# A change to a kernel

A Trainium2 kernel in raw Bass. Each change is traced through the code before it is run; then its result is given, and at the end why.

## The inputs

From the reference program:

~~~python
kernel_name = 'mk_xattn_ffn_d4_seqx_r8_612d60'
~~~

The reference program's inputs, by name, type and shape:

~~~text
x: float32 [8, 128, 128]
ctx_1024: float32 [8, 128, 128]
L0_xattn_wq_w: float32 [128, 128]
L0_xattn_wq_b: float32 [128]
L0_xattn_wk_w: float32 [128, 128]
L0_xattn_wk_b: float32 [128]
L0_xattn_wv_w: float32 [128, 128]
L0_xattn_wv_b: float32 [128]
L0_xattn_wo_w: float32 [128, 128]
L0_xattn_wo_b: float32 [128]
L0_ffn_Wg: float32 [128, 8]
L0_ffn_gamma: float32 [8, 128]
L0_ffn_beta: float32 [8, 128]
L0_ffn_W1: float32 [8, 128, 512]
L0_ffn_b1: float32 [8, 512]
L0_ffn_W2: float32 [8, 512, 128]
L0_ffn_b2: float32 [8, 128]
L1_xattn_Wk: float32 [128, 128]
L1_xattn_bk: float32 [128]
L1_xattn_Wv: float32 [128, 128]
L1_xattn_bv: float32 [128]
L1_xattn_Wq: float32 [16, 128, 128]
L1_xattn_bq: float32 [16, 128]
L1_xattn_Wo: float32 [2048, 128]
L1_xattn_bo: float32 [128]
L1_xattn_Wg: float32 [128, 512]
L1_xattn_bg: float32 [512]
L1_xattn_Wl: float32 [128, 512]
L1_xattn_bl: float32 [512]
L1_xattn_Wm: float32 [512, 128]
L1_xattn_bm: float32 [128]
L1_xattn_g1: float32 [128]
L1_xattn_b1: float32 [128]
L1_xattn_g2: float32 [128]
L1_xattn_b2: float32 [128]
L1_ffn_Wg: float32 [128, 16]
L1_ffn_bg: float32 [16]
L1_ffn_bias: float32 [16]
L1_ffn_W1: float32 [16, 128, 256]
L1_ffn_b1: float32 [16, 256]
L1_ffn_W2: float32 [16, 256, 128]
L1_ffn_b2: float32 [16, 128]
L2_xattn_Wq: float32 [128, 128]
L2_xattn_bq: float32 [128]
L2_xattn_Wk: float32 [128, 128]
L2_xattn_bk: float32 [128]
L2_xattn_Wv: float32 [128, 128]
L2_xattn_bv: float32 [128]
L2_xattn_Wo: float32 [128, 128]
L2_xattn_bo: float32 [128]
L2_ffn_router_w: float32 [8, 128]
L2_ffn_w_gate: float32 [8, 128, 512]
L2_ffn_w_up: float32 [8, 128, 512]
L2_ffn_w_down: float32 [8, 512, 128]
L3_xattn_w_sim: float32 [384]
L3_xattn_b_sim: float32 [1]
L3_xattn_W_qv: float32 [512, 128]
L3_xattn_b_qv: float32 [128]
L3_ffn_router_w: float32 [8, 128]
L3_ffn_router_b: float32 [8]
L3_ffn_w1: float32 [8, 128, 512]
L3_ffn_b1: float32 [8, 512]
L3_ffn_w2: float32 [8, 512, 128]
L3_ffn_b2: float32 [8, 128]
L3_ffn_gamma: float32 [128]
L3_ffn_beta: float32 [128]
~~~

## The kernel

This version passes the check below. Parts that the changes do not touch are left out, as marked.

~~~python
import concourse.bass as bass
from concourse import mybir
from contextlib import ExitStack
NB, P, D = 8, 128, 128
T = NB * P
H = 16
DH = D // H
E0, F0 = 8, 512
E1, F1 = 16, 256
E2, F2 = 8, 512
F3 = 512
FM = 512
# ... lines 13 to 17 left out
    at = 0
# ... lines 19 to 37 left out
def pipelined(eng, order, groups, iterations, close):
    for stage, n, back in stages(order, groups, True, False):
        stage(0, n)
    close()
    if iterations > 1:
        with eng.Fori(1, iterations) as it:
            for stage, n, back in stages(order, groups, True, True):
                stage(it - back, n)
            close()
    for stage, n, back in stages(order, groups, False, True):
        stage(iterations - 1, n)
    close()
class Steps:
    def __init__(self, eng, sem):
        self.eng, self.sem, self.n = eng, sem, 0
    def one(self):
        self.n += 1
        return 1
    def close(self):
        if self.n:
            self.eng.wait_ge(self.sem, self.n)
            self.eng.sem_inc(self.sem, -self.n)
            self.n = 0
def build(nc, x_in, ctx_in, ctxT_in, cols_in, rows_in, sq_in, w0_in, w1q_in, w1o_in, w1m_in, w1_in,
# ... lines 62 to 69 left out
    with ctx:
        def sb(name, shape, dt=F32):
            return ctx.enter_context(nc.sbuf_tensor(name, shape, dt))
        def sem(name):
            return ctx.enter_context(nc.semaphore(name))
        x = sb("x_tok", [P, NB, D])
        xn = sb("xn_tok", [P, NB, D])
        xnT = sb("xn_feat", [D, T])
        ctxT = sb("ctx_feat", [D, T])
        kT = sb("keys_feat", [D, T])
        qT = sb("queries_feat", [D, T])
        iv = sb("values_ctx", [P, NB, D])
        mv = sb("values_state", [P, NB, D])
        xm = iv
        ctx_tok = mv
        att = sb("att_tok", [P, NB, D])
# ... lines 86 to 104 left out
        qh = part(0, t=P)
        qmk = part(2, t=P)
# ... lines 107 to 121 left out
        in_hi = sb("input_hi", [D, 2, T], F32R)
# ... lines 123 to 126 left out
        wq1 = sb("wq1", [D, H, D])
        wo1 = sb("wo1", [D, H, D])
        headsT_hi, headsT_lo, headsT_hi32 = h_hi[:, 4:6, :], h_lo[:, 4:6, :], h_hi32[:, 4:6, :]
        wq_hi = (in_hi[:, 1, :], w_hi[:, 1, :])
        wq_lo = (in_lo[:, 1, :], w_lo[:, 1, :])
        wo_hi = (w2_hi[:, :, :].rearrange("p a t -> p (a t)"), h_hi[:, 6:8, :].rearrange("p a t -> p (a t)"))
        wo_lo = (w2_lo[:, :, :].rearrange("p a t -> p (a t)"), h_lo[:, 6:8, :].rearrange("p a t -> p (a t)"))
# ... lines 134 to 140 left out
        ones = sb("ones", [P, 1])
        neg_half = sb("neg_half", [P, NB])
        expert_no = sb("expert_number", [P, E1])
        stats = sb("stats", [P, NB, 6])
        mean_var = sb("mean_var", [P, NB, 2])
        var_eps = sb("var_eps", [P, NB])
        rstd = sb("rstd", [P, NB])
# ... lines 148 to 180 left out
        def col(name, i=0, n=1):
            at = COLS[name][0] + i
            return cols[:, bass.ds(at, n)] if not isinstance(at, int) else cols[:, at:at + n]
        def row(name):
            at, n = ROWS[name]
            return rows[:, at:at + n]
        def row_b(name):
            return row(name)[:, None, :].broadcast_to([P, NB, D])
        def w(name, i=0, n=None):
            at, size = SQS[name]
            return sq[:, at + i:at + i + (n or size)]
        banks = [ctx.enter_context(nc.psum_tensor(f"banks{i}", [P, 2, 512], F32)) for i in range(4)]
        bank = [banks[i // 2][:, i % 2, :] for i in range(8)]
        def b4(i):
            return bank[i][:, :].rearrange("p (a b) -> p a b", a=4)
# ... lines 196 to 214 left out
        var_ready = sem("var_ready")
        rstd_ready = sem("rstd_ready")
        norm_tok_ready = sem("norm_tok_ready")
        transposed = sem("transposed")
        feat_ready = sem("feat_ready")
        feat_ready_dve = sem("feat_ready_dve")
        projected = sem("projected")
        qkv_ready = sem("qkv_ready")
# ... lines 223 to 225 left out
        scores_done = sem("scores_done")
        neg_max_ready = sem("neg_max_ready")
        probs_ready = sem("probs_ready")
        probsT_done = sem("probsT_done")
        probsT_done_b = sem("probsT_done_b")
        inverse_wide_ready = sem("inverse_wide_ready")
        probsT_ready = sem("probsT_ready")
# ... lines 233 to 244 left out
        v_free = sem("v_free")
        v_ready = sem("v_ready")
# ... lines 247 to 261 stand in the diff
        wo_done = sem("wo_done")
        wo_free = sem("wo_free")
# ... lines 264 to 270 left out
        input_ready = sem("input_ready")
# ... lines 272 to 274 left out
        input_hi_ready = sem("input_hi_ready")
        w_in_ready = [sem("w_in_ready0"), sem("w_in_ready1")]
        w_in_free = [sem("w_in_free0"), sem("w_in_free1")]
        w_out_free = [sem("w_out_free0"), sem("w_out_free1")]
        y_done = sem("y_done")
# ... lines 280 to 288 stand in the diff
        y_copied = sem("y_copied")
        y_turned = sem("y_turned")
        y_read = sem("y_read")
# ... lines 292 to 428 left out
        def halves(eng, order, f, close, between={}, before_last=None, after_first=None):
# ... lines 430 to 534 left out
        def _(pool):
# ... lines 536 to 566 left out
            def inverse_roots(halves=(0, 1)):
                for half in halves:
                    four = slice(4 * half, 4 * half + 4)
                    pool.wait_ge(var_ready, 1)
                    pool.sem_inc(var_ready, -1)
                    pool.tensor_tensor(rstd[:, four], var_eps[:, four], neg_half[:, four], ALU.pow)\
                        .then_inc(rstd_ready, 1)
# ... lines 574 to 654 left out
            def mixed(f):
# ... lines 656 to 677 left out
                def scale(s, fc):
                    e, half, h = s // 2, s % 2, h_full[:, f.slot(s, fc), :]
                    pool.wait_ge(cw_wide_loaded[e % 2], f.wide_count(e))
                    pool.wait_ge(first_ready, f.first_count(s, fc))
                    pool.tensor_tensor(h, h, cw_wide[:, e % 2, half * 512:(half + 1) * 512], ALU.mult)\
                        .then_inc(scaled_ready, 1)
# ... lines 684 to 701 left out
            def mlp_rows():
                pool.wait_ge(rows_wanted, 1)
                pool.sem_inc(rows_wanted, -1)
                pool.tensor_tensor(mv[:, :, :], xm[:, :, :], row_b("bm1"), ALU.add).then_inc(rows_added, 1)
                pool.tensor_tensor(x[:, :, :], x[:, :, :], row_b("be2"), ALU.add).then_inc(rows_added, 1)
# ... lines 707 to 711 left out
            def low_heads(raw, hi, lo, k, count):
                pool.wait_ge(attn_rounded, count)
                pool.tensor_tensor(lo[k], head_group(raw, k), hi[k].bitcast(F32), ALU.subtract)\
                    .then_inc(attn_split, 1)
# ... lines 716 to 740 stand in the diff
                def mlp_weights(it, n):
                    part = slice(512 * (n // 2 % 2), 512 * (n // 2 % 2) + 512)
# ... lines 743 to 750 left out
                    else:
                        pool.wait_ge(st.sem, st.n)
                        pool.tensor_tensor(w_lo[:, 0, part], w_in[:, part], w_hi[:, 0, part], ALU.subtract)\
                            .then_inc(st.sem, st.one())
                    if n == 18:
# ... lines 756 to 767 stand in the diff
            inverse_roots()
            narrow_attention(False)
            split_weights(ffn0, 0)
# ... lines 771 to 779 stand in the diff
            inverse_roots((0, 0, 1, 1))
            split_weights(ffn1, 0)
            mixed(ffn1)
            inverse_roots()
# ... lines 784 to 792 left out
        def _(act):
            st = Steps(act, act_steps)
            def evacuate_transposed(dst, also=(), split=False, at=0):
                for half in range(2):
                    act.wait_ge(transposed, 1)
                    act.sem_inc(transposed, -1)
                    tokens = slice(half * 512, (half + 1) * 512)
                    act.activation(dst[:, tokens], bank[at + half][:, :], ACT.Copy).then_inc(st.sem, st.one())
                    if split:
# ... lines 802 to 804 left out
                        act.sem_inc(input_hi_ready, 1)
                act.wait_ge(st.sem, st.n)
                act.sem_inc(feat_ready, 1)
# ... lines 808 to 810 left out
            def enter_halves(f):
                def take(half):
                    act.wait_ge(transposed, 1)
                    act.sem_inc(transposed, -1)
                    tokens = slice(half * 512, (half + 1) * 512)
                    source = bank[f.entry_bank(half)][:, :]
                    act.activation(in_hi[:, 0, tokens], source, ACT.Copy).then_inc(st.sem, st.one())
                    act.activation(xnT[:, tokens], source, ACT.Copy).then_inc(st.sem, st.one())
                    act.wait_ge(st.sem, st.n)
                    act.sem_inc(input_hi_ready, 1)
                    act.sem_inc(feat_ready, 1)
                take(0)
                return take
            def narrow_attention(prune):
                def exps(it, n):
                    act.wait_ge(neg_max_ready, 1)
                    act.sem_inc(neg_max_ready, -1)
                    for i in range(8):
                        h = 8 * (n % 2) + i
                        act.activation(prob[:, n // 2 % 2, h, :], b8(n % 3)[:, i, :], ACT.Exp,
                                       bias=neg_max8[:, n % 4, i:i + 1],
# ... lines 832 to 835 left out
                    if not prune:
                        act.sem_inc(probs_ready, 1)
                def copy_first(it, n):
                    act.wait_ge(probsT_done, 1)
                    act.sem_inc(probsT_done, -1)
# ... lines 841 to 846 left out
                if prune:
                    pipelined(act, [(exps, range(UNITS), 1), (copy_first, range(UNITS), 3)], UNITS, 1, st.close)
                else:
                    pipelined(act, [(exps, range(UNITS), 1)], UNITS, 1, st.close)
            def round_heads():
                act.wait_ge(w1_attn_loaded, 32)
# ... lines 853 to 903 stand in the diff
                act.activation(gap_exp[:, :], gap[:, :], ACT.Exp).then_inc(gap_exp_ready, 1)
# ... lines 905 to 920 left out
            def mixed(f):
# ... lines 922 to 930 left out
                def high_part(s, fc):
                    j = f.slot(s, fc)
                    act.wait_ge(weighted_ready, f.weighted_count(s, fc))
                    if f.gated:
                        act.activation(h_hi[:, j, :], bank[f.up_bank(s, fc)][:, :], ACT.Copy).then_inc(hi_ready, 1)
# ... lines 936 to 993 left out
                for half in range(2):
                    act.wait_ge(outputs_done, f.outputs_count(f.steps - 2 + half))
                    act.activation(y_feat[:, 4 * half:4 * half + 4, :], b4(f.sums[half]), ACT.Copy)\
                        .then_inc(sums_ready, 1)
            act.wait_ge(cols_loaded, 16)
            evacuate_transposed(xnT)
            narrow_attention(False)
            evacuate_transposed(xnT)
# ... lines 1002 to 1016 stand in the diff
            evacuate_transposed(xnT)
            narrow_attention(True)
            mixed(ffn2)
            evacuate_transposed(xnT, also=[feat_ready_dve])
            for g in range(2):
                act.wait_ge(x3_neg, 1)
                act.sem_inc(x3_neg, -1)
                for i in range(4):
                    b = 4 * g + i
                    act.activation(prob[:, 0, b, :], b4(g)[:, i, :], ACT.Exp,
                                   bias=neg_max[:, g, i:i + 1], accum_out=z[:, 0, b:b + 1])\
# ... lines 1028 to 1038 left out
        def _(pe):
            def mm(o, l, rh, start=True, stop=True, **kw):
                return pe.matmul(o, l, rh, start=start, stop=stop, **kw)
            def transpose_half(half, src, at):
                pe.wait_ge(norm_tok_ready, 1)
                pe.sem_inc(norm_tok_ready, -1)
                for i in range(4):
                    t = pe.transpose(b4(at)[:, i, :], src[:, 4 * half + i, :], ident[:, :])
                t.then_inc(transposed, 1)
            def transpose_tiles(src):
                for half in range(2):
                    transpose_half(half, src, half)
            def project(weight, src, at, halves=(0, 1), done=projected):
# ... lines 1052 to 1059 stand in the diff
            def split_products(o, left, right, start, stop):
                mm(o, left(LOW), right(HIGH), start=start, stop=False)
                mm(o, left(HIGH), right(LOW), start=False, stop=False)
                return mm(o, left(HIGH), right(HIGH), start=False, stop=stop)
            def narrow_attention(prune):
                def scores(it, n):
# ... lines 1066 to 1077 left out
                    m.then_inc(scores_done, 1)
                def turn(it, n):
                    pe.wait_ge(probs_ready, 1)
                    pe.sem_inc(probs_ready, -1)
# ... lines 1082 to 1095 left out
                def values(it, n):
                    pe.wait_ge(probsT_ready, 2)
                    pe.sem_inc(probsT_ready, -2)
# ... lines 1099 to 1108 left out
                def turn_sums(it, n):
# ... lines 1110 to 1152 left out
            def wide_attention():
                def queries(it, n):
                    h, tokens = n % 16, slice(n // 16 * 512, n // 16 * 512 + 512)
# ... lines 1156 to 1249 stand in the diff
                m.then_inc(router_done, 1)
            def turn_weights(experts):
# ... lines 1252 to 1269 left out
            def ffn(f, b2=None, source=None, router=None):
                def hidden(i, n):
# ... lines 1272 to 1285 left out
                    tokens = slice(half * 512, (half + 1) * 512)
                    for fc in range(f.FC):
# ... lines 1288 to 1291 left out
                        elif f.gated and (begun or fc == 3):
                            pe.wait_ge(h_ready, f.FC + (fc == 3) if begun else 1)
                        at_bank = f.hidden_bank(n, fc)
                        m = split_products(bank[at_bank][:, :],
                                           lambda part: f.w1((w_lo, w_hi)[part], sub, fc),
# ... lines 1297 to 1304 stand in the diff
                                               True, True)
                        m.then_inc(h_done, 1)
                def output(i, n):
# ... lines 1308 to 1315 left out
                    for t in range(4):
                        tokens = slice(t * P, (t + 1) * P)
# ... lines 1318 to 1324 left out
                def routing():
                    if source is not None:
                        pe.wait_ge(feat_ready, 2)
                        pe.sem_inc(feat_ready, -2)
# ... lines 1329 to 1336 left out
            def mixed(f, b2, source, router):
                def hidden(s):
# ... lines 1339 to 1349 left out
                    tokens = slice(half * 512, (half + 1) * 512)
# ... lines 1351 to 1412 left out
                def output(s):
# ... lines 1414 to 1466 left out
            pe.wait_ge(feat_ready, 1)
            pe.sem_inc(feat_ready, -1)
            project(w("wq0"), xnT, 6)
            pe.wait_ge(qkv_ready, 1)
            pe.sem_inc(qkv_ready, -1)
# ... lines 1472 to 1474 left out
            pe.wait_ge(feat_ready, 1)
            pe.sem_inc(feat_ready, -1)
            transpose_tiles(att)
            pe.wait_ge(feat_ready, 1)
            pe.sem_inc(feat_ready, -1)
            ffn(ffn0, b2_0, None, w("r0"))
            pe.wait_ge(sq_rest_loaded, 16)
# ... lines 1482 to 1492 stand in the diff
            wide_attention()
            ffn(mlp1, None, iv)
            mixed(ffn1, b2_1, xn, w("r1"))
            project(w("wk2"), ctxT, 2)
            project_tok(w("wv2"), ctxT, 4)
            transpose_tiles(xn)
            pe.wait_ge(feat_ready, 1)
            pe.sem_inc(feat_ready, -1)
            project(w("wq2"), xnT, 6)
            pe.wait_ge(qkv_ready, 1)
            pe.sem_inc(qkv_ready, -1)
# ... lines 1504 to 1507 left out
            pe.wait_ge(feat_ready, 1)
            pe.sem_inc(feat_ready, -1)
# ... lines 1510 to 1557 left out
        def _(dve):
            st = Steps(dve, dve_steps)
            def norm_stats(half, src, eps):
                batches = range(4 * half, 4 * half + 4)
                four = slice(4 * half, 4 * half + 4)
                dve.wait_ge(st.sem, st.n)
                for b in batches:
                    dve.bn_stats(stats[:, b, :], src[:, b, :]).then_inc(st.sem, st.one())
                dve.wait_ge(st.sem, st.n)
                for b in batches:
                    dve.bn_aggr(mean_var[:, b, :], stats[:, b, :]).then_inc(st.sem, st.one())
                dve.wait_ge(st.sem, st.n)
                dve.tensor_scalar(var_eps[:, four], mean_var[:, four, 1], eps, None, ALU.add)\
                    .then_inc(st.sem, st.one())
                dve.wait_ge(st.sem, st.n)
                dve.sem_inc(var_ready, 1)
            def norm_apply(half, src, dst, give=None, gamma=None, shift=None, meanwhile=None):
                batches = range(4 * half, 4 * half + 4)
                if gamma:
                    for b in batches:
                        dve.scalar_tensor_tensor(src[:, b, :], src[:, b, :], mean_var[:, b, 0:1],
                                                 row(gamma), ALU.subtract, ALU.mult)\
                            .then_inc(st.sem, st.one())
                    dve.wait_ge(st.sem, st.n)
                if meanwhile:
                    meanwhile()
                dve.wait_ge(rstd_ready, 1)
                dve.sem_inc(rstd_ready, -1)
                for b in batches:
                    if gamma:
                        dve.scalar_tensor_tensor(dst[:, b, :], src[:, b, :], rstd[:, b:b + 1], shift(b),
                                                 ALU.mult, ALU.add).then_inc(st.sem, st.one())
                    else:
                        dve.tensor_scalar(dst[:, b, :], src[:, b, :], mean_var[:, b, 0:1], rstd[:, b:b + 1],
                                          ALU.subtract, ALU.mult).then_inc(st.sem, st.one())
                dve.wait_ge(st.sem, st.n)
                if give:
                    dve.sem_inc(give, 1)
# ... lines 1596 to 1622 left out
            def copy_values(dst, at, bias):
                for half in range(2):
                    dve.wait_ge(projected, 1)
                    dve.sem_inc(projected, -1)
                    dve.tensor_tensor(dst[:, 4 * half:4 * half + 4, :], b4(at + half),
                                      row(bias)[:, None, :].broadcast_to([P, 4, D]), ALU.add)\
                        .then_inc(st.sem, st.one())
            def narrow_attention(prune):
# ... lines 1631 to 1707 left out
                def keep_values(it, n):
# ... lines 1709 to 1712 left out
                    dve.tensor_tensor(v_kept[:, :, :, :].rearrange("p b h c -> p (b h) c"),
                                      v_wide[:, :, :, :].rearrange("p b h c -> p (b h) c"),
                                      bank[7][:, 0:2 * H][:, :, None].broadcast_to([P, 2 * H, 32]),
                                      ALU.mult).then_inc(st.sem, st.one())
# ... lines 1717 to 1732 left out
            def attention_output():
                dve.wait_ge(x_bias_ready, 1)
                dve.sem_inc(x_bias_ready, -1)
                for half in range(2):
# ... lines 1737 to 1739 left out
                    dve.tensor_tensor(part, part, b4(2 + half), ALU.add).then_inc(st.sem, st.one())
                    norm_stats(half, x, 1e-5)
            def mlp_norm(half, *args):
# ... lines 1743 to 1770 stand in the diff
                    dve.wait_ge(st.sem, st.n)
                    dve.tensor_tensor(m, m, own, ALU.max).then_inc(st.sem, st.one())
                    dve.wait_ge(st.sem, st.n)
# ... lines 1774 to 1786 stand in the diff
                        .then_inc(st.sem, st.one())
                    dve.wait_ge(st.sem, st.n)
# ... lines 1789 to 1828 stand in the diff
                lg = logits[:, :, 0:experts]
# ... lines 1830 to 1852 left out
                dve.tensor_scalar(w_a[:, :], gap_exp[:, :], 1.0, None, ALU.add).then_inc(st.sem, st.one())
# ... lines 1854 to 1856 left out
                dve.tensor_tensor(w_b[:, :], w_a[:, :], gap_exp[:, :], ALU.mult).then_inc(st.sem, st.one())
# ... lines 1858 to 1891 left out
            def split_input(half):
                tokens = slice(half * 512, (half + 1) * 512)
                dve.wait_ge(input_hi_ready, 1)
                dve.sem_inc(input_hi_ready, -1)
                dve.tensor_tensor(in_lo[:, 0, tokens], xnT[:, tokens], in_hi[:, 0, tokens],
                                  ALU.subtract).then_inc(input_ready, 1)
            def scaled_input(e, sub):
                for half in range(2):
                    tokens = slice(half * 512, (half + 1) * 512)
# ... lines 1901 to 1906 left out
            def ffn(f, finish, between={}, before_last=None):
# ... lines 1908 to 1922 left out
                def output(i, n):
# ... lines 1924 to 2009 left out
            def residual_into(dst):
                def finish(e, n, ps):
                    part = dst[:, 4 * n:4 * n + 4, :]
                    dve.tensor_tensor(part, part, ps, ALU.add).then_inc(st.sem, st.one())
# ... lines 2014 to 2027 left out
            dve.sem_inc(qkv_ready, 1)
# ... lines 2029 to 2039 left out
            def weights0():
                route(E0, [], give=[cw_ready])
                dve.tensor_tensor(cw_sum[:, :], w_a[:, :], w_b[:, :], ALU.add).then_inc(st.sem, st.one())
                dve.wait_ge(st.sem, st.n)
                for b in range(NB):
                    dve.scalar_tensor_tensor(x[:, b, :], xn[:, b, :], cw_sum[:, b:b + 1], x[:, b, :],
                                             ALU.mult, ALU.add).then_inc(st.sem, st.one())
                dve.wait_ge(st.sem, st.n)
            def last_half():
                add_biases()
                norm_stats(0, x, 1e-5)
            ffn(ffn0, combine, {0: weights0, 2: lambda: copy_weights(E0)}, last_half)
            dve.wait_ge(input_ready, 2)
# ... lines 2053 to 2063 stand in the diff
            def block_norm(half):
                norm_half(half, mv, x, 1e-6, None, "g2", x_of)
                if half == 1:
                    split_input(0)
                norm_half(half, x, xn, 1e-5, norm_tok_ready)
# ... lines 2069 to 2086 left out
            dve.sem_inc(qkv_ready, 1)
# ... lines 2088 to 2114 left out
            for g in range(2):
                dve.wait_ge(x3_sims, 1)
                dve.sem_inc(x3_sims, -1)
                four = slice(4 * g, 4 * g + 4)
# ... lines 2119 to 2124 left out
            for g in range(2):
                dve.wait_ge(x3_exp, 1)
                dve.sem_inc(x3_exp, -1)
                four = slice(4 * g, 4 * g + 4)
# ... lines 2129 to 2249 left out
~~~

## The check

Each version is built for the chip and then run in the instruction-level simulator with its race detector on. The run must end, and the outputs must be finite and agree with the reference within bounds. A version can fail by a data race, a semaphore race, a deadlock, NaN or inf, wrong values, a read of memory that it has not written, or a refusal by the build. The simulator fills memory that was never written with NaN and refuses most reads of bytes that still belong to an earlier tile.

## Change 1, to the kernel above

~~~diff
--- before.py
+++ after.py
@@ -247,15 +247,16 @@
         probsT_copied = sem("probsT_copied")
         y_attn_done = sem("y_attn_done")
         heads_q_done = sem("heads_q_done")
-        q_free = sem("q_free")
         qh_ready = sem("qh_ready")
-        qh_ready_pool = sem("qh_ready_pool")
+        wide_scores_done = sem("wide_scores_done")
+        wide_max_ready = sem("wide_max_ready")
+        wide_probs_ready = sem("wide_probs_ready")
+        wide_probsT_done = sem("wide_probsT_done")
+        wide_probsT_ready = sem("wide_probsT_ready")
         qmk_ready = sem("qmk_ready")
-        probs_ready_dve = sem("probs_ready_dve")
         self_w_ready = sem("self_w_ready")
         mva_ready = sem("mva_ready")
         pv_done = sem("pv_done")
-        own_free = sem("own_free")
         heads_ready = sem("heads_ready")
         headsT_done = sem("headsT_done")
         headsT_ready = sem("headsT_ready")
@@ -280,9 +281,7 @@
         y_free = sem("y_free")
         projected_act = sem("projected_act")
         keys_ready = sem("keys_ready")
-        state_keys_ready = sem("state_keys_ready")
         state_values_ready = sem("state_values_ready")
-        state_values_read = sem("state_values_read")
         attn_rounded = sem("attn_rounded")
         attn_split = sem("attn_split")
         headsT_hi_ready = sem("headsT_hi_ready")
@@ -716,25 +715,21 @@
             def wide_attention():
                 def self_products(it, n):
                     if n % 16 == 0:
-                        pool.wait_ge(state_keys_ready, 1)
-                        pool.sem_inc(state_keys_ready, -1)
-                    pool.wait_ge(qh_ready_pool, 1)
-                    pool.sem_inc(qh_ready_pool, -1)
+                        pool.wait_ge(keys_ready, 3 + n // 16)
+                    pool.wait_ge(qh_ready, n + 1)
                     tok = slice(n // 16 * 512, n // 16 * 512 + 512)
                     pool.tensor_tensor(scratch[:, 2 + n % 2, :], scratch[:, n % 2, :], qT[:, tok], ALU.mult)\
                         .then_inc(qmk_ready, 1)
                 def self_values(it, n):
-                    if n == 0:
-                        pool.wait_ge(state_values_ready, 1)
-                        pool.sem_inc(state_values_ready, -1)
-                    pool.wait_ge(self_w_ready, 1)
-                    pool.sem_inc(self_w_ready, -1)
+                    if n % 16 == 0:
+                        pool.wait_ge(state_values_ready, 1 + n // 16)
+                    pool.wait_ge(self_w_ready, n + 1)
                     four = slice(n // 16 * 4, n // 16 * 4 + 4)
                     pool.tensor_tensor(mva[:, n % 2, :, :], mv[:, four, :],
                                        self_w[:, n % 2, :, None].broadcast_to([P, 4, D]), ALU.mult)\
                         .then_inc(mva_ready, 1)
                 def add_row(it, n):
-                    four = slice(0, 4) if n == 6 else slice(4, 8)
+                    four = slice(0, 4) if n == 9 else slice(4, 8)
                     pool.tensor_tensor(xn[:, four, :], xn[:, four, :],
                                        row("bo1")[:, None, :].broadcast_to([P, 4, D]), ALU.add)\
                         .then_inc(x_bias_ready, 1)
@@ -756,12 +751,12 @@
                         pool.wait_ge(st.sem, st.n)
                         pool.sem_inc(w_in_ready[0], 1)
                         pool.sem_inc(w_loaded_free, 1)
-                pipelined(pool, [(lambda it, n: inverse_roots((0,)), (15,), 8), (self_values, range(32), 2),
-                                 (self_products, range(32), 0),
-                                 (lambda it, n: low_heads(wq1, wq_hi, wq_lo, 1, 2), (1,), 0),
-                                 (lambda it, n: low_heads(wo1, wo_hi, wo_lo, 0, 3), (2,), 0),
-                                 (lambda it, n: low_heads(wo1, wo_hi, wo_lo, 1, 4), (4,), 0),
-                                 (add_row, (6, 8), 0), (mlp_weights, (12, 14, 16, 18), 0)],
+                pipelined(pool, [(lambda it, n: inverse_roots((0,)), (15,), 11), (self_values, range(32), 4),
+                                 (self_products, range(32), 1),
+                                 (lambda it, n: low_heads(wo1, wo_hi, wo_lo, 0, 3), (3,), 0),
+                                 (lambda it, n: low_heads(wq1, wq_hi, wq_lo, 1, 2), (5,), 0),
+                                 (lambda it, n: low_heads(wo1, wo_hi, wo_lo, 1, 4), (7,), 0),
+                                 (add_row, (9, 11), 0), (mlp_weights, (12, 14, 16, 18), 0)],
                           32, 1, st.close)
             for sub in range(2):
                 pool.sem_inc(w_in_free[sub], 1)
@@ -771,9 +766,8 @@
             inverse_roots()
             inverse_roots()
             split_other_experts(ffn0)
-            inverse_roots((0,))
             low_heads(wq1, wq_hi, wq_lo, 0, 1)
-            inverse_roots((1,))
+            inverse_roots()
             wide_attention()
             inverse_roots((1,))
             mlp_rows()
@@ -853,51 +847,45 @@
                 for raw, hi in ((wq1, wq_hi), (wo1, wo_hi)):
                     for k in range(2):
                         act.activation(hi[k], head_group(raw, k), ACT.Copy).then_inc(attn_rounded, 1)
-            def evacuate_keys(dst, at):
+            def evacuate_context_keys():
                 for half in range(2):
-                    act.wait_ge(projected_act, 1)
-                    act.sem_inc(projected_act, -1)
-                    act.activation(dst[:, half * 512:(half + 1) * 512], bank[at + half][:, :], ACT.Identity,
-                                   bias=col("bk1")).then_inc(st.sem, st.one())
-            def take_tokens(at):
-                for half in range(2):
-                    act.wait_ge(transposed, 1)
-                    act.sem_inc(transposed, -1)
-                    tokens = slice(half * 512, (half + 1) * 512)
-                    for dst in (in_hi[:, 0, tokens], xnT[:, tokens]):
-                        act.activation(dst, bank[at + half][:, :], ACT.Copy).then_inc(st.sem, st.one())
-                    act.wait_ge(st.sem, st.n)
-                    act.sem_inc(input_hi_ready, 1)
-                    act.sem_inc(feat_ready, 1)
+                    act.wait_ge(projected_act, half + 1)
+                    act.activation(kT[:, half * 512:(half + 1) * 512], bank[2 + half][:, :], ACT.Identity,
+                                   bias=col("bk1")).then_inc(keys_ready, 1)
+            def evacuate_state_keys(it, half):
+                act.wait_ge(projected_act, half + 3)
+                act.activation(qT[:, half * 512:(half + 1) * 512], bank[2 + half][:, :], ACT.Identity,
+                               bias=col("bk1")).then_inc(keys_ready, 1)
+            def take_tokens(it, half):
+                act.wait_ge(transposed, 1)
+                act.sem_inc(transposed, -1)
+                tokens = slice(half * 512, (half + 1) * 512)
+                act.activation(in_hi[:, 0, tokens], bank[4 + half][:, :], ACT.Copy)\
+                    .then_inc(input_hi_ready, 1)
+                act.activation(xnT[:, tokens], bank[4 + half][:, :], ACT.Copy).then_inc(feat_ready, 1)
             def wide_attention():
                 def copy_probsT(it, n):
-                    act.wait_ge(probsT_done, 1)
-                    act.sem_inc(probsT_done, -1)
+                    act.wait_ge(wide_probsT_done, n + 1)
                     act.activation(probT[:, 0, 4 * (n % 2):4 * (n % 2) + 4, :], b4(3), ACT.Copy)\
-                        .then_inc(probsT_ready, 1)
+                        .then_inc(wide_probsT_ready, 1)
                 def round_headsT(it, n):
-                    act.wait_ge(headsT_done, 1)
-                    act.sem_inc(headsT_done, -1)
+                    act.wait_ge(headsT_done, n + 1)
                     act.activation(headsT_hi[:, n % 2, :], bank[5][:, :], ACT.Copy).then_inc(headsT_hi_ready, 1)
                 def copy_sums(it, n):
-                    act.wait_ge(wo_done, 1)
-                    act.sem_inc(wo_done, -1)
+                    act.wait_ge(wo_done, 1 + n // 16)
                     act.activation(y_wide, bank[6][:, :], ACT.Copy).then_inc(y_copied, 1)
                 def exps(it, n):
-                    act.wait_ge(neg_max_ready, 1)
-                    act.sem_inc(neg_max_ready, -1)
+                    act.wait_ge(wide_max_ready, n + 1)
                     for i in range(4):
                         act.activation(prob[:, 0, 4 * (n % 2) + i, :], b4(1 + n % 2)[:, i, :],
                                        ACT.Exp, bias=neg_max[:, n % 8, i:i + 1], scale=SC1,
                                        accum_out=z[:, 0, 4 * (n % 2) + i:4 * (n % 2) + i + 1])\
-                            .then_inc(st.sem, st.one())
+                            .then_inc(wide_probs_ready, 1)
                     act.activation(self_exp[:, n % 2, :], self_arg[:, n % 2, :], ACT.Exp)\
-                        .then_inc(st.sem, st.one())
-                    act.wait_ge(st.sem, st.n)
-                    act.sem_inc(probs_ready, 1)
-                    act.sem_inc(probs_ready_dve, 1)
-                pipelined(act, [(round_headsT, range(32), 5), (copy_probsT, range(32), 3),
-                                (copy_sums, (15, 31), 6), (exps, range(32), 1)], 32, 1, st.close)
+                        .then_inc(wide_probs_ready, 1)
+                pipelined(act, [(take_tokens, (1,), 0), (evacuate_state_keys, (1,), 0),
+                                (round_headsT, range(32), 5), (exps, range(32), 2),
+                                (copy_probsT, range(32), 3), (copy_sums, (15, 31), 6)], 32, 1, st.close)
             def router_exp():
                 act.wait_ge(gap_ready, 1)
                 act.sem_inc(gap_ready, -1)
@@ -1002,15 +990,9 @@
             evacuate_transposed(kT, also=[feat_ready_dve])
             ffn(ffn0, False)
             round_heads()
-            evacuate_keys(kT, 2)
-            act.wait_ge(st.sem, st.n)
-            act.sem_inc(keys_ready, 1)
-            take_tokens(4)
-            evacuate_keys(qT, 2)
-            act.wait_ge(st.sem, st.n)
-            act.sem_inc(state_keys_ready, 2)
-            act.sem_inc(keys_ready, 1)
-            st.close()
+            evacuate_context_keys()
+            take_tokens(0, 0)
+            evacuate_state_keys(0, 0)
             wide_attention()
             ffn(mlp1)
             mixed(ffn1)
@@ -1052,8 +1034,8 @@
                 for half in halves:
                     mm(bank[at + half][:, :], weight, src[:, half * 512:(half + 1) * 512])\
                         .then_inc(done, 1)
-            def project_tok(weight, src, at):
-                for b in range(NB):
+            def project_tok(weight, src, at, halves=(0, 1)):
+                for b in range(4 * halves[0], 4 * halves[-1] + 4):
                     m = mm(b4(at + b // 4)[:, b % 4, :], src[:, b * P:(b + 1) * P], weight)
                     if b % 4 == 3:
                         m.then_inc(projected, 1)
@@ -1156,94 +1138,74 @@
                     if n % 16 == 0:
                         pe.wait_ge(input_ready, 1)
                         pe.sem_inc(input_ready, -1)
-                    if n in (0, 8):
-                        pe.wait_ge(attn_split, 1 + n // 8)
-                    pe.wait_ge(q_free, 1)
-                    pe.sem_inc(q_free, -1)
+                    if n == 0:
+                        pe.wait_ge(attn_split, 1)
+                    elif n == 8:
+                        pe.wait_ge(attn_split, 3)
+                    if n > 0:
+                        pe.wait_ge(qh_ready, n)
                     split_products(bank[0][:, :], lambda part: head_part((wq_lo, wq_hi)[part], h),
                                    lambda part: (in_lo, in_hi)[part][:, 0, tokens], True, True)\
                         .then_inc(heads_q_done, 1)
+                def turn_state(it, n):
+                    transpose_half(1, xn, 5)
                 def state_rest(it, n):
                     pe.wait_ge(feat_ready, 1)
                     pe.sem_inc(feat_ready, -1)
                     project(w("wk1"), xnT, 2, (1,), projected_act)
                     project_tok(w("wv1"), xnT, 4)
+                def self_scores(it, n):
+                    pe.wait_ge(qmk_ready, n + 1)
+                    for i in range(4):
+                        at = 4 * (n % 2) + i
+                        mm(bank[7][:, at:at + 1], qmk[:, n % 2, i, :], ones[:, :])
                 def scores(it, n):
-                    if n == 0:
-                        pe.wait_ge(qkv_ready, 1)
-                        pe.sem_inc(qkv_ready, -1)
-                    if n == 1:
-                        pe.wait_ge(keys_ready, 1)
-                        pe.sem_inc(keys_ready, -1)
-                    pe.wait_ge(qh_ready, 1)
-                    pe.sem_inc(qh_ready, -1)
                     for i in range(4):
                         b = n // 16 * 4 + i
-                        mm(b4(1 + n % 2)[:, i, :], qh[:, n % 2, i, :], kT[:, b * P:(b + 1) * P])
-                    pe.wait_ge(qmk_ready, 1)
-                    pe.sem_inc(qmk_ready, -1)
-                    pe.wait_ge(own_free, 1)
-                    pe.sem_inc(own_free, -1)
-                    for i in range(4):
-                        at = 4 * (n % 2) + i
-                        m = mm(bank[7][:, at:at + 1], qmk[:, n % 2, i, :], ones[:, :])
-                    m.then_inc(scores_done, 1)
+                        m = mm(b4(1 + n % 2)[:, i, :], qh[:, n % 2, i, :], kT[:, b * P:(b + 1) * P])
+                    m.then_inc(wide_scores_done, 1)
                 def turn(it, n):
-                    pe.wait_ge(probs_ready, 1)
-                    pe.sem_inc(probs_ready, -1)
+                    pe.wait_ge(wide_probs_ready, 5 * (n + 1))
                     if n == 20:
                         pe.wait_ge(y_read, 1)
-                        pe.sem_inc(y_read, -1)
                     for i in range(4):
                         t = pe.transpose(b4(3)[:, i, :], prob[:, 0, 4 * (n % 2) + i, :], ident[:, :])
-                    t.then_inc(probsT_done, 1)
+                    t.then_inc(wide_probsT_done, 1)
                 def values(it, n):
                     if n == 0:
-                        pe.wait_ge(state_values_read, 1)
-                        pe.sem_inc(state_values_read, -1)
-                    else:
-                        pe.wait_ge(heads_ready, 1)
-                    pe.wait_ge(probsT_ready, 1)
-                    pe.sem_inc(probsT_ready, -1)
+                        pe.wait_ge(state_values_ready, 2)
+                    pe.wait_ge(wide_probsT_ready, n + 1)
                     for i in range(4):
                         m = mm(b4(4)[:, i, :], probT[:, 0, 4 * (n % 2) + i, :], iv[:, n // 16 * 4 + i, :])
                     m.then_inc(pv_done, 1)
                 def turn_heads(it, n):
-                    pe.wait_ge(heads_ready, 1)
-                    pe.sem_inc(heads_ready, -1)
-                    if n > 0:
-                        pe.wait_ge(headsT_ready, 1)
+                    pe.wait_ge(heads_ready, 4 * (n + 1))
                     for i in range(4):
                         t = pe.transpose(b4(5)[:, i, :], heads[:, n % 2, i, :], ident[:, :])
                     t.then_inc(headsT_done, 1)
                 def output(it, n):
                     h = n % 16
-                    pe.wait_ge(headsT_ready, 1)
-                    pe.sem_inc(headsT_ready, -1)
-                    if n in (0, 8):
-                        pe.wait_ge(attn_split, 3 + n // 8)
-                    if n == 16:
+                    if n == 0:
+                        pe.wait_ge(attn_split, 2)
+                    elif n == 8:
+                        pe.wait_ge(attn_split, 4)
+                    elif n == 16:
                         pe.wait_ge(y_copied, 1)
+                    pe.wait_ge(headsT_ready, n + 1)
                     m = split_products(bank[6][:, :], lambda part: head_part((wo_lo, wo_hi)[part], h),
                                        lambda part: (headsT_lo, headsT_hi)[part][:, n % 2, :],
                                        h == 0, h == H - 1)
                     if h == H - 1:
                         m.then_inc(wo_done, 1)
                 def turn_sums(it, n):
-                    pe.wait_ge(y_copied, 1)
-                    pe.sem_inc(y_copied, -1)
+                    pe.wait_ge(y_copied, 1 + n // 16)
                     for i in range(4):
                         t = pe.transpose(b4(3)[:, i, :], y_wide[:, i * P:(i + 1) * P], ident[:, :])
                     t.then_inc(y_turned, 1)
-                pe.sem_inc(q_free, 1)
-                pipelined(pe, [(queries, range(32), 0), (state_rest, (0,), 0), (scores, range(32), 1),
-                               (output, range(32), 6), (values, range(32), 3), (turn_sums, (15, 31), 7),
-                               (turn_heads, range(32), 4), (turn, range(32), 2)],
-                          32, 1, lambda: None)
-                pe.wait_ge(q_free, 1)
-                pe.sem_inc(q_free, -1)
-                pe.wait_ge(own_free, 1)
-                pe.sem_inc(own_free, -1)
+                pipelined(pe, [(queries, range(32), 0), (turn_state, (0,), 0), (output, range(32), 6),
+                               (self_scores, range(32), 1), (turn_heads, range(32), 4),
+                               (scores, range(32), 1), (state_rest, (0,), 1), (values, range(32), 3),
+                               (turn_sums, (15, 31), 7), (turn, range(32), 2)], 32, 1, lambda: None)
             def route(weight, experts, src, at=7):
                 for b in range(NB):
                     m = mm(bank[at][:, b * experts:(b + 1) * experts], src[:, b * P:(b + 1) * P], weight)
@@ -1297,8 +1259,7 @@
                                            lambda part: (in_lo, in_hi)[part][:, at, tokens], True, True)
                         if f.gated:
                             if not begun and fc == 0:
-                                pe.wait_ge(y_read, 1)
-                                pe.sem_inc(y_read, -1)
+                                pe.wait_ge(y_read, 2)
                             m = split_products(bank[3 + at_bank][:, :],
                                                lambda part: f.up((w_lo, w_hi)[part], sub, fc),
                                                lambda part: (in_lo, in_hi)[part][:, at, tokens],
@@ -1482,11 +1443,10 @@
             project(w("wk1"), ctxT, 2, (0, 1), projected_act)
             pe.wait_ge(y_free, 4)
             pe.sem_inc(y_free, -4)
+            project_tok(w("wv1"), ctxT, 6, (0,))
             transpose_half(0, xn, 4)
-            project_tok(w("wv1"), ctxT, 6)
-            transpose_half(1, xn, 5)
-            pe.wait_ge(keys_ready, 1)
-            pe.sem_inc(keys_ready, -1)
+            project_tok(w("wv1"), ctxT, 6, (1,))
+            pe.wait_ge(keys_ready, 2)
             pe.wait_ge(feat_ready, 1)
             pe.sem_inc(feat_ready, -1)
             project(w("wk1"), xnT, 2, (0,), projected_act)
@@ -1743,28 +1703,24 @@
                 norm_half(half, att, xm, 1e-6, norm_tok_ready, "g1", lambda b: row("be1"), *args)
             def wide_attention():
                 def queries(it, n):
-                    dve.wait_ge(heads_q_done, 1)
-                    dve.sem_inc(heads_q_done, -1)
+                    dve.wait_ge(heads_q_done, n + 1)
                     dve.tensor_scalar(scratch[:, n % 2, :], bank[0][:, :], col("bq1", n % 16), None, ALU.add)\
-                        .then_inc(st.sem, st.one())
-                    dve.wait_ge(st.sem, st.n)
-                    dve.sem_inc(qh_ready, 1)
-                    dve.sem_inc(qh_ready_pool, 1)
-                    dve.sem_inc(q_free, 1)
+                        .then_inc(qh_ready, 1)
                 def state_values(it, n):
-                    copy_values(mv, 4, "bv1")
-                    dve.wait_ge(st.sem, st.n)
-                    dve.sem_inc(state_values_ready, 1)
-                    dve.sem_inc(state_values_read, 1)
+                    for half in range(2):
+                        dve.wait_ge(projected, 1)
+                        dve.sem_inc(projected, -1)
+                        dve.tensor_tensor(mv[:, 4 * half:4 * half + 4, :], b4(4 + half),
+                                          row("bv1")[:, None, :].broadcast_to([P, 4, D]), ALU.add)\
+                            .then_inc(state_values_ready, 1)
+                def second_tokens(it, n):
                     split_input(1)
                 def low_headsT(it, n):
-                    dve.wait_ge(headsT_hi_ready, 1)
-                    dve.sem_inc(headsT_hi_ready, -1)
+                    dve.wait_ge(headsT_hi_ready, n + 1)
                     dve.tensor_tensor(headsT_lo[:, n % 2, :], bank[5][:, :], headsT_hi32[:, n % 2, :],
                                       ALU.subtract).then_inc(headsT_ready, 1)
                 def maxima(it, n):
-                    dve.wait_ge(scores_done, 1)
-                    dve.sem_inc(scores_done, -1)
+                    dve.wait_ge(wide_scores_done, n + 1)
                     own = bank[7][:, 4 * (n % 2):4 * (n % 2) + 4]
                     m = row_max[:, n % 2, :]
                     dve.tensor_reduce(m, b4(1 + n % 2), X_AX, ALU.max).then_inc(st.sem, st.one())
@@ -1774,13 +1730,9 @@
                     dve.tensor_scalar(neg_max[:, n % 8, :], m, -SC1, None, ALU.mult).then_inc(st.sem, st.one())
                     dve.wait_ge(st.sem, st.n)
                     dve.scalar_tensor_tensor(self_arg[:, n % 2, :], own, SC1, neg_max[:, n % 8, :],
-                                             ALU.mult, ALU.add).then_inc(st.sem, st.one())
-                    dve.wait_ge(st.sem, st.n)
-                    dve.sem_inc(neg_max_ready, 1)
-                    dve.sem_inc(own_free, 1)
+                                             ALU.mult, ALU.add).then_inc(wide_max_ready, 1)
                 def weights(it, n):
-                    dve.wait_ge(probs_ready_dve, 1)
-                    dve.sem_inc(probs_ready_dve, -1)
+                    dve.wait_ge(wide_probs_ready, 5 * (n + 1))
                     four = slice(4 * (n % 2), 4 * (n % 2) + 4)
                     total, inv = z[:, 1, four], r[:, 0, 4 * (n % 4):4 * (n % 4) + 4]
                     dve.tensor_tensor(total, z[:, 0, four], self_exp[:, n % 2, :], ALU.add)\
@@ -1789,40 +1741,55 @@
                     dve.reciprocal(inv, total).then_inc(st.sem, st.one())
                     dve.wait_ge(st.sem, st.n)
                     dve.tensor_tensor(self_w[:, n % 2, :], self_exp[:, n % 2, :], inv, ALU.mult)\
-                        .then_inc(st.sem, st.one())
-                    dve.wait_ge(st.sem, st.n)
-                    dve.sem_inc(self_w_ready, 1)
+                        .then_inc(self_w_ready, 1)
                 def heads_out(it, n):
-                    dve.wait_ge(pv_done, 1)
-                    dve.sem_inc(pv_done, -1)
-                    dve.wait_ge(mva_ready, 1)
-                    dve.sem_inc(mva_ready, -1)
+                    dve.wait_ge(mva_ready, n + 1)
+                    dve.wait_ge(pv_done, n + 1)
                     for i in range(4):
                         dve.scalar_tensor_tensor(heads[:, n % 2, i, :], b4(4)[:, i, :],
                                                  r[:, 0, 4 * (n % 4) + i:4 * (n % 4) + i + 1],
                                                  mva[:, n % 2, i, :], ALU.mult, ALU.add)\
-                            .then_inc(st.sem, st.one())
-                    dve.wait_ge(st.sem, st.n)
-                    dve.sem_inc(heads_ready, 1)
+                            .then_inc(heads_ready, 1)
                 def residual(it, n):
                     four = slice(n // 16 * 4, n // 16 * 4 + 4)
                     if n == 15:
                         dve.wait_ge(x_bias_ready, 2)
                         dve.sem_inc(x_bias_ready, -2)
-                    dve.wait_ge(y_turned, 1)
-                    dve.sem_inc(y_turned, -1)
-                    dve.tensor_tensor(att[:, four, :], xn[:, four, :], b4(3), ALU.add)\
-                        .then_inc(st.sem, st.one())
-                    dve.wait_ge(st.sem, st.n)
-                    dve.sem_inc(y_read, 1)
+                    dve.wait_ge(y_turned, 1 + n // 16)
+                    dve.tensor_tensor(att[:, four, :], xn[:, four, :], b4(3), ALU.add).then_inc(y_read, 1)
+                def statistics(it, b):
+                    dve.wait_ge(y_read, 1)
+                    for i in (b, b + 1):
+                        dve.bn_stats(stats[:, i, :], att[:, i, :]).then_inc(st.sem, st.one())
+                def variance(it, n):
+                    dve.wait_ge(st.sem, st.n)
+                    for b in range(4):
+                        dve.bn_aggr(mean_var[:, b, :], stats[:, b, :]).then_inc(st.sem, st.one())
+                    dve.wait_ge(st.sem, st.n)
+                    dve.tensor_scalar(var_eps[:, 0:4], mean_var[:, 0:4, 1], 1e-6, None, ALU.add)\
+                        .then_inc(var_ready, 1)
+                def centre(it, b):
+                    dve.wait_ge(st.sem, st.n)
+                    for i in (b, b + 1):
+                        dve.scalar_tensor_tensor(att[:, i, :], att[:, i, :], mean_var[:, i, 0:1], row("g1"),
+                                                 ALU.subtract, ALU.mult).then_inc(st.sem, st.one())
+                def scale(it, b):
+                    dve.wait_ge(st.sem, st.n)
+                    if b == 0:
+                        dve.wait_ge(rstd_ready, 1)
+                        dve.sem_inc(rstd_ready, -1)
+                    for i in (b, b + 1):
+                        dve.scalar_tensor_tensor(xm[:, i, :], att[:, i, :], rstd[:, i:i + 1], row("be1"),
+                                                 ALU.mult, ALU.add).then_inc(st.sem, st.one())
+                    if b == 2:
+                        dve.wait_ge(st.sem, st.n)
+                        dve.sem_inc(norm_tok_ready, 1)
                 st.close()
-                dve.sem_inc(own_free, 1)
-                pipelined(dve, [(heads_out, range(32), 4), (queries, range(32), 0), (state_values, (0,), 0),
-                                (low_headsT, range(32), 5), (weights, range(32), 2), (maxima, range(32), 1),
-                                (residual, (15, 31), 7),
-                                (lambda it, n: norm_stats(0, att, 1e-6), (15,), 8),
-                                (lambda it, n: norm_apply(0, att, xm, norm_tok_ready, "g1", lambda b: row("be1")),
-                                 (15,), 9)], 32, 1, st.close)
+                pipelined(dve, [(low_headsT, range(32), 5), (heads_out, range(32), 4), (weights, range(32), 3),
+                                (queries, range(32), 0), (maxima, range(32), 1), (state_values, (0,), 1),
+                                (second_tokens, (0,), 2), (residual, (15, 31), 7),
+                                (statistics, (0, 2), 23), (variance, (0,), 26), (centre, (0, 2), 27),
+                                (scale, (0, 2), 30)], 32, 1, st.close)
             def route(experts, biases, give=(), at=7):
                 dve.wait_ge(router_done, 1)
                 dve.sem_inc(router_done, -1)
@@ -2053,11 +2020,9 @@
             dve.sem_inc(input_ready, -2)
             norm_apply(0, x, xn, norm_tok_ready)
             norm_stats(1, x, 1e-5)
+            split_input(0)
             norm_apply(1, x, xn, norm_tok_ready)
-            split_input(0)
             copy_values(iv, 6, "bv1")
-            dve.wait_ge(st.sem, st.n)
-            dve.sem_inc(qkv_ready, 1)
             wide_attention()
             mlp_norm(1, lambda: split_input(0))
             dve.sem_inc(rows_wanted, 1)
~~~

### Trace

1. Hunks in order.
- Semaphores: `q_free`, `own_free`, `qh_ready_pool`, `probs_ready_dve`, `state_keys_ready` and `state_values_read` go; `wide_*` arrive.
- Pool: `self_products` and `self_values` wait on rising counts; `add_row` moves to trips 9 and 11; stage offsets move; `low_heads` calls move to trips 3, 5 and 7; the two half `inverse_roots` calls merge.
- ACT: `evacuate_context_keys`, `evacuate_state_keys` and a per-half `take_tokens` on `in_hi`, `xnT`, banks 4/5; increments ride on the activations.
- PE: `project_tok` takes halves; `self_scores` (bank 7) splits from `scores` (banks 1/2); `turn_state` added; transposes and value products reorder; `y_read` becomes a count.
- DVE: rising counts; norm work for `mlp1` spreads over ticks 23 to 32; `split_input(0)` moves ahead of the second `norm_apply`; the `qkv_ready` increment after `copy_values` goes.

2. Weight splits. `round_heads` raises `attn_rounded` in the order wq 0, wq 1, wo 0, wo 1. The `low_heads` calls now run wq 0 (wait 1), wo 0 (wait 3), wq 1 (wait 2), wo 1 (wait 4), so `attn_split` reads 1, 2, 3, 4. PE wants 1 at `queries(0)`, 2 at `output(0)`, 3 at `queries(8)` and 4 at `output(8)`. Each count names its own piece; this closes.

3. Keys. `evacuate_context_keys` raises `keys_ready` to 2 and PE waits for 2 before `project(w("wk1"), xnT, 2, (0,), projected_act)` overwrites bank 2. ACT waits `projected_act` at 1, 2, 3, 4; the fourth comes from `state_rest`. Pool waits 3 at n=0 and 4 at n=16. The removed `qkv_ready` pair guarded `iv`: `values(0)` now waits `state_values_ready` 2, which DVE gives at tick 1, after `copy_values(iv, 6, "bv1")` and `st.close()`. It closes.

4. Bank 3. `turn(n)` runs in PE tick n+2. Does ACT's `copy_probsT(n-1)` still read bank 3? In that tick PE first issues `values(n-1)`, which waits `wide_probsT_ready` n, so the copy is finished. `turn(20)` waits `y_read` 1 and `mlp1` waits `y_read` 2. Closed.

5. Banks 4 and 5. `values(n)` in tick n+3 follows `turn_heads(n-1)`, which waited `heads_ready` 4n, so `heads_out(n-1)` has read bank 4. `turn_heads(n)` waits 4(n+1); DVE issues `low_headsT(n-1)` ahead of `heads_out(n)` in tick n+4, and the Trainium skill describes the VectorE queue as strict FIFO. The read of bank 5 precedes.

6. Token hand-over. The old `take_tokens` issued both copies, then `act.wait_ge(st.sem, st.n)`, then `act.sem_inc(input_hi_ready, 1)`. The new text is
`act.activation(in_hi[:, 0, tokens], ...).then_inc(input_hi_ready, 1)`
`act.activation(xnT[:, tokens], ...).then_inc(feat_ready, 1)`.
So `input_hi_ready` speaks only for the first copy. Its reader is `split_input`: `dve.wait_ge(input_hi_ready, 1)`, then `tensor_tensor(in_lo[:, 0, tokens], xnT[:, tokens], in_hi[:, 0, tokens], ALU.subtract)`. It reads `xnT`, which the second activation writes. Does another wait cover that?

7. Half 1. `second_tokens` runs in DVE tick 2. Tick 1 ran `state_values(0)`, which waits `projected` from PE's `project_tok(w("wv1"), xnT, 4)`. PE issued that after `pe.wait_ge(feat_ready, 1)`, which the half-1 `xnT` copy raised. Half 1 is therefore ordered through PE.

8. Half 0. The DVE order is `norm_apply(0, x, xn, norm_tok_ready)`, `norm_stats(1, x, 1e-5)`, `split_input(0)`. The waits before the read are `st.sem` (DVE's own), `rstd_ready` (Pool, before the half-0 give) and `input_hi_ready` 1. Nothing in `norm_stats` waits on ACT or PE. The `feat_ready` increment of the half-0 `xnT` copy is consumed by PE only, before the half-0 `wk1` projection, and no DVE wait on `projected` falls between. Hence the ACT write of `xnT[:, 0:512]` and the DVE read of the same bytes are unordered. If DVE is already waiting, the read begins as the first activation ends, while the second activation still has 512 columns to write. `in_hi` would be subtracted from the old `xnT` contents. This is a data race in SBUF.

9. Bank 7. `own_free` is gone; does `self_scores(n)` still follow `maxima(n-1)`? PE reaches `self_scores(n)` in tick n+1. For n=5: `queries(6)` waits `qh_ready` 6, `output(0)` waits `headsT_ready` 1, and `self_scores(5)` waits `qmk_ready` 6. DVE tick 5 issues `weights(2)`, `queries(5)`, then `maxima(4)`. Pool's `self_products(5)` waits `qh_ready` 6, which comes before `maxima(4)`; its previous stage, `self_values(2)`, needs only `weights(2)`. The last `turn` in PE tick 5 is `turn(3)`, which orders `maxima(3)` only. So PE may write columns 4 to 7 of bank 7 while DVE reads columns 0 to 3 in `maxima(4)`. The bytes are disjoint, but the Trainium skill's PSUM page states that a TensorE write against a VectorE access in one bank and quadrant collides even at disjoint columns. This is a second unordered pair, later than step 8.

10. Remaining places. `heads_out` reads `mva` after `mva_ready` n+1 and `pv_done` n+1. `probT` slots alternate, and `values(n-2)` precedes `turn(n-1)` on PE, whose result the next copy into that slot follows. `scores(n)` overwrites bank 1 + n%2 after `turn(n-2)` of the preceding tick waited for the exponentials of n-2, themselves after `maxima(n-2)`. Bank 0 is covered by `qh_ready` n. `statistics` reads `att` at tick 23 after `y_read` 1, raised in tick 22. No wait cycle appears in the startup ticks: `turn_state` needs `norm_tok_ready`, given before `wide_attention` on DVE.

11. Weighing. Step 8 comes first in program order and lacks an ordering edge on every schedule; step 9 adds a possible bank conflict of the same class. A stale value might also spoil the numbers, but the race detector should meet the unordered `xnT` access first. The forecast is a data race between ACT's half-0 `xnT` copy and DVE's `split_input(0)`.

Verdict before the run: it fails with a data race (chance of passing: 5 in 100).

### Result

The version failed with a data race.

~~~text
RaceCondition: Single-core race (core 0)
READ(xn_feat) without proper synchronization with prior op WRITE(xn_feat) which is Activation instruction #207, but this READ is only synchronized with Activation instructions through #206.
Prior Instruction I-1808 : ACT Activation out=[dt.float32@xn_feat_set:[[1024, 128], [1, 512]]] in=[dt.float32@banks2_set:[[1024, 128], [1, 512]], 0, 1, 0] func=ActivationFunctionType.Copy  update:S[feat_ready]++1
Current Instruction I-8716 : DVE TensorTensor out=[dt.float32r@input_lo_set:[[2048, 128], [1, 512]]] in=[dt.float32@xn_feat_set:[[1024, 128], [1, 512]], dt.float32r@input_hi_set:[[2048, 128], [1, 512]]] op=AluOpType.subtract  update:S[input_ready]++1
~~~

## Trying a fix

Step 8 found it: ACT #207 writes `xnT`, DVE I-8716 is ordered through #206 only. The patch also closes step 9's bank 7 pair, and a cycle at tick 26: `inverse_roots` precedes `self_values(22)`, which `heads_out(22)` awaits before `variance`.

~~~diff
--- before.py
+++ after.py
@@ -752,5 +752,5 @@
                         pool.sem_inc(w_in_ready[0], 1)
                         pool.sem_inc(w_loaded_free, 1)
-                pipelined(pool, [(lambda it, n: inverse_roots((0,)), (15,), 11), (self_values, range(32), 4),
+                pipelined(pool, [(lambda it, n: inverse_roots((0,)), (15,), 12), (self_values, range(32), 4),
                                  (self_products, range(32), 1),
                                  (lambda it, n: low_heads(wo1, wo_hi, wo_lo, 0, 3), (3,), 0),
@@ -862,6 +862,9 @@
                 tokens = slice(half * 512, (half + 1) * 512)
                 act.activation(in_hi[:, 0, tokens], bank[4 + half][:, :], ACT.Copy)\
-                    .then_inc(input_hi_ready, 1)
-                act.activation(xnT[:, tokens], bank[4 + half][:, :], ACT.Copy).then_inc(feat_ready, 1)
+                    .then_inc(st.sem, st.one())
+                act.activation(xnT[:, tokens], bank[4 + half][:, :], ACT.Copy).then_inc(st.sem, st.one())
+                act.wait_ge(st.sem, st.n)
+                act.sem_inc(input_hi_ready, 1)
+                act.sem_inc(feat_ready, 1)
             def wide_attention():
                 def copy_probsT(it, n):
@@ -1157,4 +1160,6 @@
                 def self_scores(it, n):
                     pe.wait_ge(qmk_ready, n + 1)
+                    if n > 0:
+                        pe.wait_ge(wide_max_ready, n)
                     for i in range(4):
                         at = 4 * (n % 2) + i
~~~

Both copies finish before `input_hi_ready` rises. `self_scores(n)` waits for `maxima(n-1)`, which needs only PE work of the previous tick, so no new cycle arises. Pool's `inverse_roots` moves to tick 27, after `self_values(22)` and before `scale` at tick 30. `st.close()` clears the extra steps. The main risk is another unordered pair in the rewritten counts, or a left-out stage order that differs. Chance of passing: 77 in 100.

The patched version failed with a data race.

~~~text
RaceCondition: Single-core race (core 0)
READ(att_tok) without proper synchronization with prior op WRITE(att_tok) which is DVE instruction #793, but this READ is only synchronized with DVE instructions through #792.
Prior Instruction I-9585 : DVE TensorTensor wait:S[y_turned]>=2 out=[dt.float32@att_tok_set+512:[[1024, 128], [1, 512]]] in=[dt.float32@xn_tok_set+512:[[1024, 128], [1, 512]], dt.float32@banks1_set+512:[[1024, 128], [1, 512]]] op=AluOpType.add  update:S[y_read]++1
Current Instruction I-9589 : DVE BNStats wait:S[dve_steps]>=0 out=[dt.float32@stats_set+24:[[48, 128], [1, 6]]] in=[dt.float32@att_tok_set+512:[[1024, 128], [1, 128]]]  update:S[dve_steps]++1
~~~

### A second try, on top of the first

The `xnT` race is gone; the run reached the tail of `wide_attention`, where a fault that the first one hid now shows. I-9585 is `residual(31)`: it waits `y_turned` 2, writes `att[:, 4:8, :]` and raises `y_read`. I-9589 is the first `bn_stats` of `mlp_norm(1, ...)`, reading batch 4. Its only wait is `dve_steps` at 0, because `st.close()` cleared the steps and the change moved the increment of `residual` from `st.sem` to `y_read`. DVE is thus ordered through #792, not #793. The first half has `dve.wait_ge(y_read, 1)` in `statistics`; the second has nothing. The repair needs a DVE wait for `y_read` 2 before `mlp_norm(1, ...)`. Placed there, it leaves the direct increment and the counts that PE awaits as they are.

~~~diff
--- before.py
+++ after.py
@@ -2030,4 +2030,5 @@
             copy_values(iv, 6, "bv1")
             wide_attention()
+            dve.wait_ge(y_read, 2)
             mlp_norm(1, lambda: split_input(0))
             dve.sem_inc(rows_wanted, 1)
~~~

`residual(15)` and `residual(31)` raise `y_read` to 2, and the printed lines no longer lower it, so the wait is met once the second add ends and orders every later DVE read of `att`. It waits on DVE's own finished work, so it adds no cycle. The other direct increments on DVE feed other engines or are waited for. What remains is the risk of a further hidden pair in `ffn(mlp1)` or later. Chance of passing: 85 in 100.

The patched version passed the check.

The run confirms that no fault is left that the check finds; the patched version was not run on a chip. The `take_tokens` hunk and the `dve.wait_ge(y_read, 2)` hunk cure the two races.

The bank 7 and tick 26 hunks were tested only together with the rest. That tick 26 held a cycle rests on the order made by `stages`, whose lines are left out.

The bank 7 wait gives up some overlap of `self_scores` with `maxima`. ACT's direct increments in `take_tokens` are given up too. Counting `residual` in `st.sem` again, with a wait and then a hand-written increment of `y_read`, would also mend the second race.

## Why change 1 failed

The deciding rule, from code and messages: an increment on a compute instruction speaks for its own instruction and earlier compute instructions on that engine, never later ones. `act.wait_ge(st.sem, st.n)` protected the copies before. The second rule: a wait on `st.sem` covers a write counted on another semaphore only if it counts a later instruction of that engine, even when the reader is on the same engine. After `residual(31)` there was no such instruction before the read.

A chip could be harmed: by the Trainium skill's overview the engines run independently unless a semaphore joins them, so DVE could subtract from stale `xnT`. Not run there.

The trace in hindsight. Step 8 decided it, prepared by step 6. Step 7 rightly set half 1 aside.

Steps 2 to 5, 7, 9 and 10 rest on the tick order made by `stages`, whose lines are left out; step 8 does not.

Step 9's second pair recounts, but no run tests it alone. The patched version orders it with `pe.wait_ge(wide_max_ready, n)`; the old kernel had `own_free`. Its effect on a chip is not run.

The trace did not look at how `mlp_norm(1, ...)` reads `att` after `residual(31)`, which is where the second race stood. It also looked for wait cycles only in the startup ticks, and so missed the one that the first try names at tick 26.

To carry over. When a wait plus a hand-written `sem_inc` after several instructions becomes a `then_inc` on one of them, list every buffer that the waiter reads or overwrites. Check that the increment rides on the last of those instructions that touches one of them, or on a later one, unless another wait orders the pair. Then list the later uses on the same engine, which may lose the order that the old step count gave.
